# Four-layer residual GNN stack in raw Bass: one-hot matmul scatter, indirect-DMA gathers and hand-written semaphores

A Trainium2 kernel in raw Bass, reviewed for correctness before it was run.

## The reference

~~~python
import numpy as np
import jax
import jax.numpy as jnp
def _softmax(x, axis=-1):
    return jax.nn.softmax(x, axis=axis)
def _gelu(x):
    return jax.nn.gelu(x, approximate=True)
def _silu(x):
    return jax.nn.silu(x)
def _sigmoid(x):
    return jax.nn.sigmoid(x)
def _layernorm(x, axis=-1, eps=1e-05):
    m = jnp.mean(x, axis=axis, keepdims=True)
    v = jnp.var(x, axis=axis, keepdims=True)
    return (x - m) / jnp.sqrt(v + eps)
def _scatter_add(tgt, idx, src, axis=0):
    return tgt.at[idx].add(src)
def _segment_sum(src, seg, n):
    return jax.ops.segment_sum(src, seg, n)
kernel_name = 'mk_gnn_resnorm_d4_gnn_r32_76701a'
def setup_inputs(seed: int=0):
    np.random.seed(seed)
    _w = jnp.asarray
    def _rec_inputs():
        import jax
        import jax.numpy as jnp
        _gk = jax.random.key(seed)
        x = -0.0003713 + 1 * jax.random.normal(jax.random.fold_in(_gk, 1), (3125, 128), jnp.float32)
        src = jax.random.randint(jax.random.fold_in(_gk, 2), (100000,), 0, 3125, jnp.int32)
        dst = jax.random.randint(jax.random.fold_in(_gk, 3), (100000,), 0, 3125, jnp.int32)
        _o = jnp.argsort(dst, stable=True)
        src = src[_o]
        dst = dst[_o]
        edge_weight = jax.random.uniform(jax.random.fold_in(_gk, 13), (100000,), jnp.float32, 0.0, 1)
        return (x, src, dst, edge_weight)
    x, src, dst, edge_weight = _rec_inputs()
    def _L0_gnn_setup():
        import jax, jax.numpy as jnp
        import numpy as np
        N = 3125
        E = 100000
        D_IN = 128
        D_OUT = 128
        key = jax.random.key(seed)
        k1, k2, k3, k4, k5, k6 = jax.random.split(key, 6)
        x = jax.random.normal(k1, (N, D_IN), dtype=jnp.float32)
        edge_row = jax.random.randint(k2, (E,), 0, N)
        edge_col = jax.random.randint(k3, (E,), 0, N)
        edge_val = jax.random.uniform(k4, (E,), dtype=jnp.float32)
        stdv = 1.0 / np.sqrt(D_OUT)
        weight = jax.random.uniform(k5, (D_IN, D_OUT), dtype=jnp.float32, minval=-stdv, maxval=stdv)
        bias = jax.random.uniform(k6, (D_OUT,), dtype=jnp.float32, minval=-stdv, maxval=stdv)
        return {'x': x, 'edge_row': edge_row, 'edge_col': edge_col, 'edge_val': edge_val, 'weight': weight, 'bias': bias}
    _L0_gnn_all = _L0_gnn_setup()
    _L0_gnn_in = {k: v for k, v in _L0_gnn_all.items() if k in ('weight', 'bias')}
    del _L0_gnn_all
    def _L1_gnn_setup():
        import jax, jax.numpy as jnp
        import numpy as np
        N_NODES = 3125
        N_EDGES = 18750
        DIM = 128
        key = jax.random.key(seed)
        k = jax.random.split(key, 6)
        h = jax.random.normal(k[0], (N_NODES, DIM), dtype=jnp.float32)
        edge_index = jax.random.randint(k[1], (2, N_EDGES), 0, N_NODES, dtype=jnp.int64)
        s = 1.0 / np.sqrt(DIM)
        W_self = jax.random.normal(k[2], (DIM, DIM), dtype=jnp.float32) * s
        b_self = jax.random.normal(k[3], (DIM,), dtype=jnp.float32) * s
        W_nei = jax.random.normal(k[4], (DIM, DIM), dtype=jnp.float32) * s
        b_nei = jax.random.normal(k[5], (DIM,), dtype=jnp.float32) * s
        return {'h': h, 'edge_index': edge_index, 'W_self': W_self, 'b_self': b_self, 'W_nei': W_nei, 'b_nei': b_nei}
    _L1_gnn_all = _L1_gnn_setup()
    _L1_gnn_in = {k: v for k, v in _L1_gnn_all.items() if k in ('W_self', 'b_self', 'W_nei', 'b_nei')}
    del _L1_gnn_all
    def _L2_gnn_setup():
        import jax, jax.numpy as jnp
        import numpy as np
        N_NODES = 50000
        N_EDGES = 25000
        D_IN = 128
        D_EMB = 128
        D_HID = 2 * D_EMB
        key = jax.random.key(seed)
        ks = jax.random.split(key, 9)
        x = jax.random.normal(ks[0], (N_NODES, D_IN), dtype=jnp.float32)
        edge_index = jax.random.randint(ks[1], (2, N_EDGES), 0, N_NODES, dtype=jnp.int32)
        s = 1.0 / np.sqrt(D_IN)
        W_l = jax.random.uniform(ks[2], (D_IN, D_HID), jnp.float32, -s, s)
        b_l = jax.random.uniform(ks[3], (D_HID,), jnp.float32, -s, s)
        W_r = jax.random.uniform(ks[4], (D_IN, D_HID), jnp.float32, -s, s)
        sh = 1.0 / np.sqrt(D_HID)
        Wm1 = jax.random.uniform(ks[5], (D_HID, D_HID), jnp.float32, -sh, sh)
        bm1 = jax.random.uniform(ks[6], (D_HID,), jnp.float32, -sh, sh)
        Wm2 = jax.random.uniform(ks[7], (D_HID, D_EMB), jnp.float32, -sh, sh)
        bm2 = jax.random.uniform(ks[8], (D_EMB,), jnp.float32, -sh, sh)
        return {'x': x, 'edge_index': edge_index, 'W_l': W_l, 'b_l': b_l, 'W_r': W_r, 'Wm1': Wm1, 'bm1': bm1, 'Wm2': Wm2, 'bm2': bm2}
    _L2_gnn_all = _L2_gnn_setup()
    _L2_gnn_in = {k: v for k, v in _L2_gnn_all.items() if k in ('W_l', 'b_l', 'W_r', 'Wm1', 'bm1', 'Wm2', 'bm2')}
    del _L2_gnn_all
    def _L3_gnn_setup():
        import jax, jax.numpy as jnp
        import numpy as np
        ALPHA = 0.2
        LN_EPS = 1e-05
        N_NODES = 3125
        N_EDGES = 50000
        F_IN = 128
        F_OUT = 128
        key = jax.random.key(seed)
        k_x, k_e, k_w, k_a = jax.random.split(key, 4)
        x = jax.random.normal(k_x, (N_NODES, F_IN), dtype=jnp.float32)
        edge = jax.random.randint(k_e, (2, N_EDGES), 0, N_NODES, dtype=jnp.int64)
        std_w = 1.414 * np.sqrt(2.0 / (F_IN + F_OUT))
        W = jax.random.normal(k_w, (F_IN, F_OUT), dtype=jnp.float32) * std_w
        std_a = 1.414 * np.sqrt(2.0 / (1 + 2 * F_OUT))
        a = jax.random.normal(k_a, (2 * F_OUT,), dtype=jnp.float32) * std_a
        bias = jnp.zeros((F_OUT,), dtype=jnp.float32)
        gamma = jnp.ones((F_OUT,), dtype=jnp.float32)
        beta = jnp.zeros((F_OUT,), dtype=jnp.float32)
        return {'input': x, 'edge': edge, 'W': W, 'a': a, 'bias': bias, 'gamma': gamma, 'beta': beta}
    _L3_gnn_all = _L3_gnn_setup()
    _L3_gnn_in = {k: v for k, v in _L3_gnn_all.items() if k in ('W', 'a', 'bias', 'gamma', 'beta')}
    del _L3_gnn_all
    return {'x': x, 'src': src, 'dst': dst, 'edge_weight': edge_weight, 'L0_gnn_weight': _L0_gnn_in['weight'], 'L0_gnn_bias': _L0_gnn_in['bias'], 'L1_gnn_W_self': _L1_gnn_in['W_self'], 'L1_gnn_b_self': _L1_gnn_in['b_self'], 'L1_gnn_W_nei': _L1_gnn_in['W_nei'], 'L1_gnn_b_nei': _L1_gnn_in['b_nei'], 'L2_gnn_W_l': _L2_gnn_in['W_l'], 'L2_gnn_b_l': _L2_gnn_in['b_l'], 'L2_gnn_W_r': _L2_gnn_in['W_r'], 'L2_gnn_Wm1': _L2_gnn_in['Wm1'], 'L2_gnn_bm1': _L2_gnn_in['bm1'], 'L2_gnn_Wm2': _L2_gnn_in['Wm2'], 'L2_gnn_bm2': _L2_gnn_in['bm2'], 'L3_gnn_W': _L3_gnn_in['W'], 'L3_gnn_a': _L3_gnn_in['a'], 'L3_gnn_bias': _L3_gnn_in['bias'], 'L3_gnn_gamma': _L3_gnn_in['gamma'], 'L3_gnn_beta': _L3_gnn_in['beta']}
def reference(x, src, dst, edge_weight, L0_gnn_weight, L0_gnn_bias, L1_gnn_W_self, L1_gnn_b_self, L1_gnn_W_nei, L1_gnn_b_nei, L2_gnn_W_l, L2_gnn_b_l, L2_gnn_W_r, L2_gnn_Wm1, L2_gnn_bm1, L2_gnn_Wm2, L2_gnn_bm2, L3_gnn_W, L3_gnn_a, L3_gnn_bias, L3_gnn_gamma, L3_gnn_beta):
    import jax
    import jax.numpy as jnp
    def _L0_gnn_ref(x, edge_row, edge_col, edge_val, weight, bias):
        import jax, jax.numpy as jnp
        import numpy as np
        N = 3125
        E = 100000
        D_IN = 128
        D_OUT = 128
        support = x @ weight
        msgs = support[edge_col] * edge_val[:, None]
        out = jax.ops.segment_sum(msgs, edge_row, num_segments=N)
        return out + bias
    def _L1_gnn_ref(h, edge_index, W_self, b_self, W_nei, b_nei):
        import jax, jax.numpy as jnp
        import numpy as np
        N_NODES = 3125
        N_EDGES = 18750
        DIM = 128
        src, dst = (edge_index[0], edge_index[1])
        n = h.shape[0]
        msgs = h[src]
        agg = jax.ops.segment_sum(msgs, dst, num_segments=n)
        deg = jax.ops.segment_sum(jnp.ones_like(dst, dtype=h.dtype), dst, num_segments=n)
        deg = jnp.clip(deg, 1.0, None)[:, None]
        mean = agg / deg
        out = h @ W_self.T + b_self + mean @ W_nei.T + b_nei
        return jax.nn.relu(out)
    def _L2_gnn_ref(x, edge_index, W_l, b_l, W_r, Wm1, bm1, Wm2, bm2):
        import jax, jax.numpy as jnp
        import numpy as np
        N_NODES = 50000
        N_EDGES = 25000
        D_IN = 128
        D_EMB = 128
        D_HID = 2 * D_EMB
        n = x.shape[0]
        src, dst = (edge_index[0], edge_index[1])
        msg = x[src]
        agg_sum = jax.ops.segment_sum(msg, dst, num_segments=n)
        deg = jax.ops.segment_sum(jnp.ones((src.shape[0],), x.dtype), dst, num_segments=n)
        agg = agg_sum / jnp.maximum(deg, 1.0)[:, None]
        h = jax.nn.relu(agg @ W_l + x @ W_r + b_l)
        h = jax.nn.relu(h @ Wm1 + bm1)
        return h @ Wm2 + bm2
    def _L3_gnn_ref(input, edge, W, a, bias, gamma, beta):
        import jax, jax.numpy as jnp
        import numpy as np
        ALPHA = 0.2
        LN_EPS = 1e-05
        N_NODES = 3125
        N_EDGES = 50000
        F_IN = 128
        F_OUT = 128
        N = input.shape[0]
        F = W.shape[1]
        src, dst = (edge[0], edge[1])
        h = input @ W + bias
        s_src = h @ a[:F]
        s_dst = h @ a[F:]
        e = jax.nn.leaky_relu(s_src[src] + s_dst[dst], ALPHA)
        e = jnp.exp(e - jnp.max(e))
        rowsum = jax.ops.segment_sum(e, src, num_segments=N) + 1e-08
        h_prime = jax.ops.segment_sum(e[:, None] * h[dst], src, num_segments=N)
        h_prime = h_prime / rowsum[:, None]
        h_prime = h_prime + input
        mu = jnp.mean(h_prime, axis=-1, keepdims=True)
        var = jnp.var(h_prime, axis=-1, keepdims=True)
        h_norm = (h_prime - mu) / jnp.sqrt(var + LN_EPS) * gamma + beta
        return jax.nn.elu(h_norm)
    edge_index = jnp.stack([src, dst])
    x = _layernorm(x + _L0_gnn_ref(x, src, dst, edge_weight, L0_gnn_weight, L0_gnn_bias), axis=-1)
    x = _layernorm(x + _L1_gnn_ref(x, edge_index, L1_gnn_W_self, L1_gnn_b_self, L1_gnn_W_nei, L1_gnn_b_nei), axis=-1)
    x = _layernorm(x + _L2_gnn_ref(x, edge_index, L2_gnn_W_l, L2_gnn_b_l, L2_gnn_W_r, L2_gnn_Wm1, L2_gnn_bm1, L2_gnn_Wm2, L2_gnn_bm2), axis=-1)
    x = _layernorm(x + _L3_gnn_ref(x, edge_index, L3_gnn_W, L3_gnn_a, L3_gnn_bias, L3_gnn_gamma, L3_gnn_beta), axis=-1)
    return x
_drawn_inputs = setup_inputs
def setup_inputs(seed=0):
    import zlib
    import numpy as np
    out = dict(_drawn_inputs(seed))
    spreads = {'L3_gnn_bias': (0.0, 0.1), 'L3_gnn_gamma': (1.0, 0.2), 'L3_gnn_beta': (0.0, 0.1)}
    factors = {'L2_gnn_b_l': 6.994, 'L2_gnn_bm1': 3.501}
    for name, (base, spread) in spreads.items():
        noise = np.random.default_rng([zlib.crc32(name.encode()), seed]).standard_normal(out[name].shape)
        drawn = base * np.exp(spread * noise) if base else spread * noise
        out[name] = jnp.asarray(drawn.astype(out[name].dtype))
    for name, factor in factors.items():
        out[name] = (out[name] * factor).astype(out[name].dtype)
    return out
~~~

## The kernel

A first version; none has passed the check yet.

The kernel runs four graph layers (weighted sum, mean, two-matrix mean with an MLP, attention), each with a residual add and a layer norm, and keeps node features resident in SBUF. Each edge pass takes 800 chunks of 125 edges. GpSimd gathers rows from a DRAM table, VectorE builds a one-hot matrix and scaled messages, and TensorE accumulates message-transpose times one-hot into seven PSUM banks. Dense steps run as numbered rounds over seven column groups: `mm_done` announces a filled bank, and `ev_dve` or `ev_act` announces an emptied one. Attention uses a global maximum, aggregates before applying W3, and adds the bias back through the row sum.

~~~python
from contextlib import ExitStack
import concourse.bass as bass
from concourse import mybir
ALU = mybir.AluOpType
ACT = mybir.ActivationFunctionType
AX_X = mybir.AxisListType.X
F32 = mybir.dt.float32
I32 = mybir.dt.int32
RMAX = bass.bass_isa.ReduceOp.max
LN_EPS = 1e-5
ALPHA = 0.2
SUM_EPS = 1e-8
def gnn_stack(nc, x_in, src, dst, edge_weight, w0, b0, w_selfT, b_self, w_neiT, b_nei,
              w_l, b_l, w_r, wm1, bm1, wm2, bm2, w3, a3, b3, gamma, beta, out):
    N, D = x_in.shape
    E = src.shape[0]
    P = 125
    H = N // P
    EC = E // P
    QB = 4
    QW = QB * P
    GROUPS = [(q * QW, min(QW, N - q * QW)) for q in range(-(-N // QW))]
    NQ = len(GROUPS)
    BLOCKS = [list(range(q * QB, min(H, (q + 1) * QB))) for q in range(NQ)]
    assert H * P == N and EC * P == E and EC % 2 == 0 and D == 128
    HALVES = w_l.shape[1] // D
    with ExitStack() as ctx:
        def sb(name, shape, dt=F32):
            return ctx.enter_context(nc.sbuf_tensor(name, shape, dt))
        def sem(name):
            return ctx.enter_context(nc.semaphore(name))
        acc = ctx.enter_context(nc.psum_tensor("acc", [128, 8, 512], F32))
        x = sb("x", [P, H, D])
        xT = sb("xT", [128, N])
        aggT = sb("aggT", [128, N])
        normT = sb("normT", [128, N])
        yT = sb("yT", [128, N])
        hidden = sb("hidden", [128, HALVES, N])
        x3 = sb("x3", [P, H, D])
        hid2 = [aggT, yT]
        src_i = sb("src_i", [P, EC], I32)
        dst_i = sb("dst_i", [P, EC], I32)
        src_f = sb("src_f", [P, EC])
        dst_f = sb("dst_f", [P, EC])
        w_e = sb("w_e", [P, EC])
        ones_e = sb("ones_e", [P, EC])
        s_of = [sb("s_of_dst", [P, EC]), sb("s_of_src", [P, EC])]
        node_iota = sb("node_iota", [P, N])
        ident = sb("ident", [128, 128])
        ones = sb("ones", [128, 128])
        zeros = sb("zeros", [P, 512])
        eps = sb("eps", [128, 1])
        W0, WS, WN, W3 = sb("W0", [D, D]), sb("WS", [D, D]), sb("WN", [D, D]), sb("W3", [D, D])
        WL, WR = sb("WL", [D, HALVES * D]), sb("WR", [D, HALVES * D])
        WM1 = sb("WM1", [D, HALVES, HALVES * D])
        WM2 = sb("WM2", [D, HALVES, D])
        A3 = sb("A3", [D, 2])
        B0, BS, BN_, B3, G3, BE3, BM2 = (sb(n, [D, 1]) for n in ("B0", "BS", "BN", "B3", "G3", "BE3", "BM2"))
        BL, BM1 = sb("BL", [D, HALVES]), sb("BM1", [D, HALVES])
        gidx = [sb(f"gidx{s}", [P, 1], I32) for s in range(2)]
        rows = [sb(f"rows{s}", [P, D]) for s in range(2)]
        srow = [sb(f"srow{s}", [P, 2]) for s in range(2)]
        msg = [sb(f"msg{s}", [P, D]) for s in range(2)]
        onehot = [sb(f"onehot{s}", [P, N]) for s in range(2)]
        stats = sb("stats", [P, H, 6])
        mv = sb("mv", [P, H, 2])
        rstd = sb("rstd", [P, H])
        s_node = sb("s_node", [P, H, 2])
        z_e = sb("z_e", [P, EC])
        e_e = sb("e_e", [P, EC])
        pmax = sb("pmax", [P, 1])
        gmax = sb("gmax", [P, 1])
        tmp = sb("tmp", [128, QW])
        tmp2 = sb("tmp2", [128, QW])
        tables = [x_in] + [nc.dram_tensor(f"x{n}_tab", [N, D], F32, kind="Internal").ap() for n in (1, 2, 3)]
        s_table = nc.dram_tensor("s_tab", [N, 2], F32, kind="Internal").ap()
        loaded = sem("loaded")
        consts_ready = sem("consts_ready")
        dve_chain = sem("dve_chain")
        edges_ready = sem("edges_ready")
        gidx_ready = sem("gidx_ready")
        gathered = [sem(f"gathered{s}") for s in range(2)]
        sgathered = [sem(f"sgathered{s}") for s in range(2)]
        scol_done = sem("scol_done")
        msg_ready = sem("msg_ready")
        chunk_done = sem("chunk_done")
        scatter_done = sem("scatter_done")
        agg_out = sem("agg_out")
        mm_done = sem("mm_done")
        ev_dve = sem("ev_dve")
        ev_act = sem("ev_act")
        var_ready = sem("var_ready")
        std_ready = sem("std_ready")
        elu_in = sem("elu_in")
        elu_exp = sem("elu_exp")
        x_new = sem("x_new")
        table_ready = sem("table_ready")
        s_tab_ready = sem("s_tab_ready")
        exp_in = sem("exp_in")
        exp_out = sem("exp_out")
        max_in = sem("max_in")
        max_out = sem("max_out")
        out_ready = sem("out_ready")
        out_stored = sem("out_stored")
        ROUNDS = [("fwd0", ev_dve),
                  ("lin0", ev_dve), ("back0", ev_dve), ("fwd1", ev_dve),
                  ("lin1", ev_act), ("back1", ev_dve), ("fwd2", ev_dve),
                  ("l2h0", ev_act), ("l2h1", ev_act), ("l2m0", ev_act), ("l2m1", ev_act), ("l2o", ev_dve),
                  ("back2", ev_dve), ("fwd3", ev_dve),
                  ("h3", ev_dve), ("s3", ev_dve),
                  ("lin3", ev_dve), ("back3", ev_dve), ("fwd3n", ev_dve), ("back4", ev_dve)]
        NUMBER = {name: n for n, (name, _) in enumerate(ROUNDS)}
        def filled(name, q):
            return NQ * NUMBER[name] + q + 1
        def emptied(name, q):
            n = NUMBER[name]
            same = sum(1 for _, s in ROUNDS[:n] if s is ROUNDS[n][1])
            return ROUNDS[n][1], NQ * same + q + 1
        PASSES = ["agg0", "deg", "agg1", "agg2", "rowsum", "agg3"]
        GATHERS = [p for p in PASSES if p.startswith("agg")]
        NLOAD = 4
        loads = [(x[:], x_in.rearrange("(h p) d -> p h d", p=P)),
                 (src_i[:], src.rearrange("(p c) -> p c", p=P)),
                 (dst_i[:], dst.rearrange("(p c) -> p c", p=P)),
                 (w_e[:], edge_weight.rearrange("(p c) -> p c", p=P)),
                 (W0[:], w0), (WS[:], w_selfT), (WN[:], w_neiT), (W3[:], w3), (WL[:], w_l), (WR[:], w_r),
                 (WM1[:], wm1.rearrange("(k p) n -> p k n", p=D)),
                 (WM2[:], wm2.rearrange("(k p) n -> p k n", p=D)),
                 (A3[:], a3.rearrange("(k p) -> p k", p=D)),
                 (BL[:], b_l.rearrange("(k p) -> p k", p=D)),
                 (BM1[:], bm1.rearrange("(k p) -> p k", p=D)),
                 ] + [(t[:], v.rearrange("(p k) -> p k", k=1)) for t, v in
                      ((B0, b0), (BS, b_self), (BN_, b_nei), (B3, b3), (G3, gamma), (BE3, beta), (BM2, bm2))]
        block = ctx.enter_context(nc.Block())
        @block.sync
        def _(sp):
            with nc.allow_non_contiguous_dma(reason="a bias per feature: 128 short runs each"):
                for to, frm in loads:
                    sp.dma_start(to, frm).then_inc(loaded, 16)
            for layer in (1, 2, 3):
                sp.wait_ge(x_new, layer)
                sp.dma_start(tables[layer].rearrange("(h p) d -> p h d", p=P), x[:]).then_inc(table_ready, 16)
            sp.wait_ge(emptied("s3", NQ - 1)[0], emptied("s3", NQ - 1)[1])
            sp.dma_start(s_table.rearrange("(h p) k -> p h k", p=P), s_node[:]).then_inc(s_tab_ready, 16)
            sp.wait_ge(x_new, 4)
            sp.dma_start(out.rearrange("(h p) d -> p h d", p=P), x[:]).then_inc(out_stored, 16)
            sp.wait_ge(out_stored, 16)
            sp.wait_ge(table_ready, 48)
            sp.wait_ge(s_tab_ready, 16)
        @block.gpsimd
        def _(pool):
            nc.gpsimd.iota(node_iota[:], [[1, N]], base=0, channel_multiplier=0,
                           allow_small_or_imprecise_dtypes=True).then_inc(consts_ready, 1)
            nc.gpsimd.memset(ident[:], 0.0).then_inc(consts_ready, 1)
            pool.wait_ge(consts_ready, 2)
            nc.gpsimd.affine_select(out=ident[:], in_=ident[:], compare_op=ALU.not_equal, fill=1.0, base=0,
                                    pattern=[[-1, 128]], channel_multiplier=1).then_inc(consts_ready, 1)
            pool.wait_ge(loaded, 16 * len(loads))
            n_idx = [0]
            def gather_rows(name, idx, table):
                p, g = PASSES.index(name), GATHERS.index(name)
                with pool.Fori(0, EC // 2) as i:
                    for s in range(2):
                        pool.wait_ge(chunk_done, (EC + 2) * p + i * 2 + s + 1)
                        nc.gpsimd.tensor_copy(gidx[s][:], idx[:, bass.ds(i * 2 + s, 1)]).then_inc(gidx_ready, 1)
                        pool.wait_ge(gidx_ready, n_idx[0] + i * 2 + s + 1)
                        nc.gpsimd.indirect_dma_start(
                            out=rows[s][:], out_offset=None, in_=table,
                            in_offset=bass.IndirectOffsetOnAxis(gidx[s][:, 0:1], 0)).then_inc(gathered[s], 16)
                n_idx[0] += EC
            gather_rows("agg0", dst_i, tables[0])
            pool.wait_ge(table_ready, 16)
            gather_rows("agg1", src_i, tables[1])
            pool.wait_ge(table_ready, 32)
            gather_rows("agg2", src_i, tables[2])
            pool.wait_ge(s_tab_ready, 16)
            for k, idx in enumerate((dst_i, src_i)):
                with pool.Fori(0, EC // 2) as i:
                    for s in range(2):
                        pool.wait_ge(scol_done, EC * k + i * 2 + s + 1)
                        nc.gpsimd.tensor_copy(gidx[s][:], idx[:, bass.ds(i * 2 + s, 1)]).then_inc(gidx_ready, 1)
                        pool.wait_ge(gidx_ready, n_idx[0] + i * 2 + s + 1)
                        nc.gpsimd.indirect_dma_start(
                            out=srow[s][:], out_offset=None, in_=s_table,
                            in_offset=bass.IndirectOffsetOnAxis(gidx[s][:, 0:1], 0)).then_inc(sgathered[s], 16)
                n_idx[0] += EC
            pool.wait_ge(max_in, 1)
            nc.gpsimd.partition_all_reduce(gmax[:], pmax[:], P, RMAX).then_inc(max_out, 1)
            pool.wait_ge(table_ready, 48)
            gather_rows("agg3", dst_i, tables[3])
        @block.tensor
        def _(pe):
            def scatter(name):
                p = PASSES.index(name)
                for q, (c0, cw) in enumerate(GROUPS):
                    last = nc.tensor.matmul(acc[:, q, 0:cw], zeros[:, 0:D], zeros[:, 0:cw], start=True, stop=False)
                last.then_inc(chunk_done, 2)
                with pe.Fori(0, EC // 2) as i:
                    for s in range(2):
                        pe.wait_ge(msg_ready, EC * p + i * 2 + s + 1)
                        for q, (c0, cw) in enumerate(GROUPS):
                            last = nc.tensor.matmul(acc[:, q, 0:cw], msg[s][:], onehot[s][:, c0:c0 + cw],
                                                    start=False, stop=False)
                        last.then_inc(chunk_done, 1)
                for q, (c0, cw) in enumerate(GROUPS):
                    nc.tensor.matmul(acc[:, q, 0:cw], zeros[:, 0:D], zeros[:, 0:cw],
                                     start=False, stop=True).then_inc(scatter_done, 1)
            def fill(name, steps):
                before = ROUNDS[NUMBER[name] - 1][0] if NUMBER[name] else None
                for q, (c0, cw) in enumerate(GROUPS):
                    if before:
                        pe.wait_ge(*emptied(before, q))
                    steps(q, c0, cw).then_inc(mm_done, 1)
            def to_nodes(name, frm):
                def steps(q, c0, cw):
                    for j, b in enumerate(BLOCKS[q]):
                        last = nc.tensor.transpose(acc[0:P, q, j * D:(j + 1) * D], frm[:, b * P:(b + 1) * P], ident[:])
                    return last
                fill(name, steps)
            def to_features(name, frm):
                def steps(q, c0, cw):
                    for j, b in enumerate(BLOCKS[q]):
                        last = nc.tensor.transpose(acc[:, q, j * P:(j + 1) * P], frm[:, b, :], ident[0:P, 0:P])
                    return last
                fill(name, steps)
            def linear(name, terms):
                def steps(q, c0, cw):
                    for n, (w, v) in enumerate(terms):
                        last = nc.tensor.matmul(acc[:, q, 0:cw], w, v[:, c0:c0 + cw],
                                                start=(n == 0), stop=(n == len(terms) - 1))
                    return last
                fill(name, steps)
            pe.wait_ge(loaded, 16 * len(loads))
            pe.wait_ge(consts_ready, 3)
            pe.wait_ge(edges_ready, 1)
            to_features("fwd0", x)
            pe.wait_ge(*emptied("fwd0", NQ - 1))
            scatter("agg0")
            pe.wait_ge(agg_out, NQ)
            linear("lin0", [(W0[:], aggT)])
            to_nodes("back0", yT)
            to_features("fwd1", x)
            pe.wait_ge(*emptied("fwd1", NQ - 1))
            scatter("deg")
            pe.wait_ge(agg_out, 2 * NQ)
            scatter("agg1")
            pe.wait_ge(agg_out, 3 * NQ)
            linear("lin1", [(WS[:], xT), (WN[:], aggT)])
            pe.wait_ge(ev_act, NQ)
            pe.wait_ge(elu_in, NQ)
            to_nodes("back1", yT)
            to_features("fwd2", x)
            pe.wait_ge(*emptied("fwd2", NQ - 1))
            scatter("agg2")
            pe.wait_ge(agg_out, 4 * NQ)
            for k in range(HALVES):
                c = slice(k * D, (k + 1) * D)
                linear(f"l2h{k}", [(WL[:, c], aggT), (WR[:, c], xT)])
            for k in range(HALVES):
                c = slice(k * D, (k + 1) * D)
                linear(f"l2m{k}", [(WM1[:, j, c], hidden[:, j]) for j in range(HALVES)])
            linear("l2o", [(WM2[:, j, :], hid2[j]) for j in range(HALVES)])
            to_nodes("back2", yT)
            to_features("fwd3", x)
            linear("h3", [(W3[:], xT)])
            def node_terms(q, c0, cw):
                for j, b in enumerate(BLOCKS[q]):
                    last = nc.tensor.matmul(acc[0:P, q, 2 * j:2 * j + 2], hidden[:, 0, b * P:(b + 1) * P], A3[:],
                                            start=True, stop=True)
                return last
            fill("s3", node_terms)
            pe.wait_ge(*emptied("s3", NQ - 1))
            scatter("rowsum")
            pe.wait_ge(agg_out, 5 * NQ)
            scatter("agg3")
            pe.wait_ge(agg_out, 6 * NQ)
            linear("lin3", [(W3[:], aggT)])
            to_nodes("back3", yT)
            to_features("fwd3n", x3)
            to_nodes("back4", yT)
        @block.scalar
        def _(act):
            def roots(n):
                act.wait_ge(var_ready, n)
                nc.scalar.activation(rstd[:], mv[:, :, 1], ACT.Sqrt, bias=eps[0:P, :]).then_inc(std_ready, 1)
            def relus(name, to, bias):
                for q, (c0, cw) in enumerate(GROUPS):
                    act.wait_ge(mm_done, filled(name, q))
                    nc.scalar.activation(to[:, c0:c0 + cw], acc[:, q, 0:cw], ACT.Relu, bias=bias).then_inc(ev_act, 1)
            roots(1)
            relus("lin1", yT, BS[:])
            roots(2)
            for k in range(HALVES):
                relus(f"l2h{k}", hidden[:, k], BL[:, k:k + 1])
            for k in range(HALVES):
                relus(f"l2m{k}", hid2[k], BM1[:, k:k + 1])
            roots(3)
            act.wait_ge(exp_in, 1)
            nc.scalar.activation(e_e[:], z_e[:], ACT.Exp).then_inc(exp_out, 1)
            roots(4)
            for q, (c0, cw) in enumerate(GROUPS):
                act.wait_ge(elu_in, NQ + q + 1)
                nc.scalar.activation(tmp2[:, 0:cw], tmp[:, 0:cw], ACT.Exp).then_inc(elu_exp, 1)
            roots(5)
        @block.vector
        def _(dve):
            chain = [0]
            def link(ins):
                chain[0] += 1
                ins.then_inc(dve_chain, 1)
                dve.wait_ge(dve_chain, chain[0])
            def scatter(name, values, key, gather):
                p = PASSES.index(name)
                with dve.Fori(0, EC // 2) as i:
                    for s in range(2):
                        dve.wait_ge(chunk_done, (EC + 2) * p + i * 2 + s + 1)
                        nc.vector.tensor_scalar(onehot[s][:], node_iota[:], key[:, bass.ds(i * 2 + s, 1)], None,
                                                ALU.is_equal)
                        if gather:
                            dve.wait_ge(gathered[s], 16 * (EC // 2 * GATHERS.index(name)) + i * 16 + 16)
                        nc.vector.tensor_scalar(msg[s][:], rows[s][:] if gather else ones[0:P, :],
                                                values[:, bass.ds(i * 2 + s, 1)], None, ALU.mult
                                                ).then_inc(msg_ready, 1)
            def sums(name, to):
                p = PASSES.index(name)
                for q, (c0, cw) in enumerate(GROUPS):
                    dve.wait_ge(scatter_done, NQ * p + q + 1)
                    to(q, c0, cw).then_inc(agg_out, 1)
            def mean(q, c0, cw):
                return nc.vector.tensor_tensor(aggT[:, c0:c0 + cw], acc[:, q, 0:cw], normT[:, c0:c0 + cw], ALU.mult)
            def layer_norm(name, n, to):
                for q in range(NQ):
                    dve.wait_ge(mm_done, filled(name, q))
                    for j, b in enumerate(BLOCKS[q]):
                        last = nc.vector.bn_stats(stats[:, b, :], acc[0:P, q, j * D:(j + 1) * D])
                link(last)
                for b in range(H):
                    last = nc.vector.bn_aggr(mv[:, b, :], stats[:, b, :])
                last.then_inc(var_ready, 1)
                dve.wait_ge(std_ready, n)
                link(nc.vector.reciprocal(rstd[:], rstd[:]))
                for q in range(NQ):
                    for j, b in enumerate(BLOCKS[q]):
                        last = nc.vector.tensor_scalar(to[:, b, :], acc[0:P, q, j * D:(j + 1) * D], mv[:, b, 0:1],
                                                       rstd[:, b:b + 1], ALU.subtract, ALU.mult)
                    last.then_inc(ev_dve, 1)
                dve.wait_ge(*emptied(name, NQ - 1))
            def copies(name, to):
                for q, (c0, cw) in enumerate(GROUPS):
                    dve.wait_ge(mm_done, filled(name, q))
                    nc.vector.tensor_copy(to[:, c0:c0 + cw], acc[:, q, 0:cw]).then_inc(ev_dve, 1)
                dve.wait_ge(*emptied(name, NQ - 1))
            def add_x(name, bias):
                for q, (c0, cw) in enumerate(GROUPS):
                    dve.wait_ge(mm_done, filled(name, q))
                    nc.vector.scalar_tensor_tensor(out=yT[:, c0:c0 + cw], in0=acc[:, q, 0:cw], scalar=bias,
                                                   in1=xT[:, c0:c0 + cw], op0=ALU.add, op1=ALU.add).then_inc(ev_dve, 1)
            nc.vector.memset(ones[:], 1.0)
            nc.vector.memset(zeros[:], 0.0)
            nc.vector.memset(eps[:], LN_EPS)
            link(nc.vector.memset(ones_e[:], 1.0))
            dve.wait_ge(loaded, 16 * len(loads))
            dve.wait_ge(consts_ready, 3)
            nc.vector.tensor_copy(src_f[:], src_i[:])
            nc.vector.tensor_tensor(BS[:], BS[:], BN_[:], ALU.add)
            link(nc.vector.tensor_copy(dst_f[:], dst_i[:]))
            nc.vector.memset(tmp2[:, 0:1], 0.0).then_inc(edges_ready, 1)
            copies("fwd0", xT)
            scatter("agg0", w_e, src_f, True)
            sums("agg0", lambda q, c0, cw: nc.vector.tensor_copy(aggT[:, c0:c0 + cw], acc[:, q, 0:cw]))
            add_x("lin0", B0[:])
            layer_norm("back0", 1, x)
            link(nc.vector.memset(tmp2[:, 0:1], 0.0))
            nc.vector.memset(tmp2[:, 0:1], 0.0).then_inc(x_new, 1)
            copies("fwd1", xT)
            scatter("deg", ones_e, dst_f, False)
            sums("deg", lambda q, c0, cw: nc.vector.tensor_scalar(normT[:, c0:c0 + cw], acc[:, q, 0:cw], 1.0, None, ALU.max))
            dve.wait_ge(agg_out, 2 * NQ)
            link(nc.vector.reciprocal(normT[:], normT[:]))
            scatter("agg1", ones_e, dst_f, True)
            sums("agg1", mean)
            for q, (c0, cw) in enumerate(GROUPS):
                dve.wait_ge(*emptied("lin1", q))
                nc.vector.tensor_tensor(yT[:, c0:c0 + cw], yT[:, c0:c0 + cw], xT[:, c0:c0 + cw], ALU.add).then_inc(elu_in, 1)
            layer_norm("back1", 2, x)
            link(nc.vector.memset(tmp2[:, 0:1], 0.0))
            nc.vector.memset(tmp2[:, 0:1], 0.0).then_inc(x_new, 1)
            copies("fwd2", xT)
            scatter("agg2", ones_e, dst_f, True)
            sums("agg2", mean)
            add_x("l2o", BM2[:])
            layer_norm("back2", 3, x)
            link(nc.vector.memset(tmp2[:, 0:1], 0.0))
            nc.vector.memset(tmp2[:, 0:1], 0.0).then_inc(x_new, 1)
            copies("fwd3", xT)
            for q, (c0, cw) in enumerate(GROUPS):
                dve.wait_ge(mm_done, filled("h3", q))
                nc.vector.tensor_scalar(hidden[:, 0, c0:c0 + cw], acc[:, q, 0:cw], B3[:], None, ALU.add).then_inc(ev_dve, 1)
            for q in range(NQ):
                dve.wait_ge(mm_done, filled("s3", q))
                nb = len(BLOCKS[q])
                nc.vector.tensor_copy(s_node[:, q * QB:q * QB + nb, :].rearrange("p h k -> p (h k)"),
                                      acc[0:P, q, 0:2 * nb]).then_inc(ev_dve, 1)
            nc.vector.memset(tmp2[:, 0:1], 0.0).then_inc(scol_done, 2)
            for k in range(2):
                with dve.Fori(0, EC // 2) as i:
                    for s in range(2):
                        dve.wait_ge(sgathered[s], 16 * (EC // 2 * k) + i * 16 + 16)
                        nc.vector.tensor_copy(s_of[k][:, bass.ds(i * 2 + s, 1)], srow[s][:, 1 - k:2 - k]).then_inc(scol_done, 1)
            dve.wait_ge(scol_done, 2 * EC + 2)
            link(nc.vector.tensor_tensor(s_of[0][:], s_of[0][:], s_of[1][:], ALU.add))
            link(nc.vector.scalar_tensor_tensor(out=z_e[:], in0=s_of[0][:], scalar=ALPHA, in1=s_of[0][:],
                                                op0=ALU.mult, op1=ALU.max))
            nc.vector.tensor_reduce(pmax[:], z_e[:], AX_X, ALU.max).then_inc(max_in, 1)
            dve.wait_ge(max_out, 1)
            nc.vector.tensor_scalar(z_e[:], z_e[:], gmax[:], None, ALU.subtract).then_inc(exp_in, 1)
            dve.wait_ge(exp_out, 1)
            scatter("rowsum", e_e, src_f, False)
            sums("rowsum", lambda q, c0, cw: nc.vector.tensor_copy(normT[:, c0:c0 + cw], acc[:, q, 0:cw]))
            scatter("agg3", e_e, src_f, True)
            sums("agg3", lambda q, c0, cw: nc.vector.tensor_copy(aggT[:, c0:c0 + cw], acc[:, q, 0:cw]))
            for q, (c0, cw) in enumerate(GROUPS):
                c = slice(c0, c0 + cw)
                link(nc.vector.tensor_scalar(tmp[:, 0:cw], normT[:, c], SUM_EPS, None, ALU.add))
                link(nc.vector.reciprocal(tmp2[:, 0:cw], tmp[:, 0:cw]))
                dve.wait_ge(mm_done, filled("lin3", q))
                link(nc.vector.scalar_tensor_tensor(out=tmp[:, 0:cw], in0=normT[:, c], scalar=B3[:], in1=acc[:, q, 0:cw],
                                                    op0=ALU.mult, op1=ALU.add))
                link(nc.vector.tensor_tensor(tmp[:, 0:cw], tmp[:, 0:cw], tmp2[:, 0:cw], ALU.mult))
                nc.vector.tensor_tensor(yT[:, c], tmp[:, 0:cw], xT[:, c], ALU.add).then_inc(ev_dve, 1)
            layer_norm("back3", 4, x3)
            for q, (c0, cw) in enumerate(GROUPS):
                c = slice(c0, c0 + cw)
                dve.wait_ge(mm_done, filled("fwd3n", q))
                link(nc.vector.tensor_scalar(yT[:, c], acc[:, q, 0:cw], G3[:], BE3[:], ALU.mult, ALU.add))
                nc.vector.tensor_scalar(tmp[:, 0:cw], yT[:, c], 0.0, None, ALU.min).then_inc(elu_in, 1)
                dve.wait_ge(elu_exp, q + 1)
                link(nc.vector.scalar_tensor_tensor(out=tmp[:, 0:cw], in0=yT[:, c], scalar=0.0, in1=tmp2[:, 0:cw],
                                                    op0=ALU.max, op1=ALU.add))
                nc.vector.scalar_tensor_tensor(out=yT[:, c], in0=tmp[:, 0:cw], scalar=-1.0, in1=xT[:, c],
                                               op0=ALU.add, op1=ALU.add).then_inc(ev_dve, 1)
            layer_norm("back4", 5, x)
            link(nc.vector.memset(tmp2[:, 0:1], 0.0))
            nc.vector.memset(tmp2[:, 0:1], 0.0).then_inc(x_new, 1)
_INS = ["x", "src", "dst", "edge_weight", "L0_gnn_weight", "L0_gnn_bias", "L1_gnn_W_self", "L1_gnn_b_self",
        "L1_gnn_W_nei", "L1_gnn_b_nei", "L2_gnn_W_l", "L2_gnn_b_l", "L2_gnn_W_r", "L2_gnn_Wm1", "L2_gnn_bm1",
        "L2_gnn_Wm2", "L2_gnn_bm2", "L3_gnn_W", "L3_gnn_a", "L3_gnn_bias", "L3_gnn_gamma", "L3_gnn_beta"]
_TRANSPOSED = ("L1_gnn_W_self", "L1_gnn_W_nei")
def kernel(**inputs):
    import numpy as np
    import concourse.bacc as bacc
    from concourse.bass_utils import run_bass_kernel_spmd
    nc = bacc.Bacc("TRN2", target_bir_lowering=False, num_devices=1)
    arrays, args = {}, []
    for name in _INS:
        a = np.asarray(inputs[name])
        a = np.ascontiguousarray(a.T if name in _TRANSPOSED else a)
        arrays[f"in_{name}"] = a
        args.append(nc.dram_tensor(f"in_{name}", a.shape, mybir.dt.from_np(a.dtype), kind="ExternalInput").ap())
    out = nc.dram_tensor("out_x", inputs["x"].shape, F32, kind="ExternalOutput").ap()
    gnn_stack(nc, *args, out)
    r = run_bass_kernel_spmd(nc, [arrays], core_ids=[0])
    return r.results[0]["out_x"]
~~~

## The check

The check is the build for the chip, then a run in the instruction-level simulator with its race detector on. The run must end, and the outputs must be finite and agree with the reference within bounds. The ways it can end:

A. it passes
B. a data race: two accesses to the same memory (SBUF, PSUM or DRAM) that nothing orders, a PSUM bank conflict among them
C. a semaphore race: a wait that different increments can meet, or an increment or clear that is not ordered with a wait and can change what the wait sees
D. deadlock or hang: instructions wait on each other for ever, whether the build finds the cycle, the simulator stops, or the run times out
E. NaN or inf turns up in an output or on the way
F. wrong values: finite, but they differ from the reference by more than the check allows
G. a read of memory that was never written or still holds another tile's data, or an access out of bounds
H. the build refuses the kernel: no space, an operand or instruction that the hardware rules do not allow, or a check of the builder such as low-precision accumulation
I. the chip stops the program with an error

## The review, before the run

Sizes. N=3125 gives P=125, H=25, EC=800, and seven groups (six of 500 columns, one of 125). SBUF adds up to about 187.6 KB per partition, under the roughly 208 KiB usable. `acc` is the whole PSUM, and every matmul output stays inside bank q (at most 512 fp32).

Scatter passes. The zeroing matmuls add 2 to `chunk_done` and each chunk adds 1, so a pass adds 802, matching `(EC + 2) * p`. Chunk c waits for base+c+1, so c=0 and c=1 need only the zeroing and c=2 needs chunk 0 finished. That frees `onehot[s]`, `msg[s]`, `rows[s]` and `gidx[s]`, because the chain runs gather, `gathered[s]`, VectorE, `msg_ready`, TensorE, `chunk_done`. `msg_ready` counts all six passes. `gathered[s]` counts only the four gathering passes through `GATHERS.index(name)` and reaches 25600. Only one gather per semaphore is in flight. `gidx_ready` follows `n_idx`: 0, 800, 1600, 2400, 3200, 4000.

Score gathers. `scol_done` starts at 2, so gather c of pass k needs the copies through c-2. The final wait `2 * EC + 2` is exact. Column `1 - k` selects s_dst for `dst_i` and s_src for `src_i`, as the reference asks.

Rounds. TensorE, VectorE and ScalarE visit the names in `ROUNDS` order, seven increments each. `emptied` counts only rounds on the same semaphore. Scatter passes sit between rounds and are guarded by `emptied(..., NQ - 1)` before and `agg_out` after. `back1` also waits for `elu_in`, so it sees the residual add.

Reused buffers. `hid2 = [aggT, yT]`: ScalarE overwrites `aggT` only after `l2m0` fills, behind every `l2h1` read in TensorE order. `add_x("l2o")` overwrites `yT` group q after the matmul that read it. `x` is rewritten only after its table store was waited on by the Pool gather. `mv` and `rstd` go through `var_ready` and `std_ready`.

VectorE against itself. Read-after-write pairs have a `link`, another wait on VectorE's own increments (`agg_out`, `scol_done`, `ev_dve`) or a cross-engine round trip. The one adjacent pair without a wait is in the `lin3` loop. `nc.vector.tensor_tensor(yT[:, c], tmp[:, 0:cw], xT[:, c], ALU.add)` reads `tmp`, and the next group's `tensor_scalar(tmp[:, 0:cw], normT[:, c], ...)` writes it. This is write-after-read on one in-order engine. The Trainium skill's VectorE page reports stale results for same-engine read-after-write, and this is the opposite direction. A detector that demands a semaphore for every same-engine conflict would still report it. In the ELU loop the `link` on `yT` closes the same gap.

PSUM. Seven accumulations are open at once, each in its own bank, each begun by a `start=True` zero matmul that covers every column later added to. The packed transposes and the two-column `s3` products are single matmuls, so clearing neighbours' written-bits costs no data. Engines touching PSUM together are on different banks.

Deadlock. SP, Pool and ScalarE wait in the order in which VectorE and TensorE produce. `x_new` reaches 4 and `table_ready` reaches 48. No cycle found.

Numerics and layout. Node n = h*125+p is used in the loads, transposes and tables alike. One-hot keys are exact in fp32. Degree is clipped at 1 before the reciprocal. The row sum is far above 1e-8. The sum of e·(xW+b) is correctly rebuilt as aggW + rowsum·b. Layer norm adds eps before the root. ELU is max(y,0)+exp(min(y,0))−1. No uninitialised read found.

Builder risk. Three uses are unusual: a pointer scalar with a loop-register offset (`key[:, bass.ds(i * 2 + s, 1)]`), `partition_all_reduce` over 125 channels, and compute increments of 2. Nothing in the code shows that any of them is illegal.

Least trust: the unlinked `tmp` reuse in the `lin3` loop, then those builder rules.

Chances: A 52%, B 18%, C 3%, D 5%, E 2%, F 5%, G 2%, H 12%, I 1%.

Forecast: A

## The result

The version failed with a data race.

~~~text
RaceCondition: Single-core race (core 0)
WRITE(tmp) without proper synchronization with prior op READ(tmp) which is DVE instruction #11558, but this WRITE is only synchronized with DVE instructions through #11557.
Prior Instruction I-2008 : DVE TensorTensor wait:S[dve_chain]>=18 out=[dt.float32@yT_set:[[3125, 128], [1, 500]]] in=[dt.float32@tmp_set:[[500, 128], [1, 500]], dt.float32@xT_set:[[3125, 128], [1, 500]]] op=AluOpType.add  update:S[ev_dve]++1
Current Instruction I-2009 : DVE TensorScalarPtr out=[dt.float32@tmp_set:[[500, 128], [1, 500]]] in=[dt.float32@normT_set+500:[[3125, 128], [1, 500]], 0.00000001] op0=AluOpType.add reverse0=False op1=AluOpType.bypass reverse1=False apply_transpose=False is_tensor_scalar_addr=False is_scalar_tensor_tensor=False is_tensor_tensor_scan=False negate_second_output=False  update:S[dve_chain]++1
~~~

## The repair

A later version passed the same check. Against the failing version:

~~~diff
--- before.py
+++ after.py
@@ -69,6 +69,7 @@
         z_e = sb("z_e", [P, EC])
         e_e = sb("e_e", [P, EC])
         pmax = sb("pmax", [P, 1])
+        pause = sb("pause", [P, 1])
         gmax = sb("gmax", [P, 1])
         tmp = sb("tmp", [128, QW])
         tmp2 = sb("tmp2", [128, QW])
@@ -164,6 +165,7 @@
                         pool.wait_ge(chunk_done, (EC + 2) * p + i * 2 + s + 1)
                         nc.gpsimd.tensor_copy(gidx[s][:], idx[:, bass.ds(i * 2 + s, 1)]).then_inc(gidx_ready, 1)
                         pool.wait_ge(gidx_ready, n_idx[0] + i * 2 + s + 1)
+                        nc.gpsimd.tensor_tensor(pause[:], ident[0:P, 0:1], ident[0:P, 0:1], ALU.add)
                         nc.gpsimd.indirect_dma_start(
                             out=rows[s][:], out_offset=None, in_=table,
                             in_offset=bass.IndirectOffsetOnAxis(gidx[s][:, 0:1], 0)).then_inc(gathered[s], 16)
@@ -180,6 +182,7 @@
                         pool.wait_ge(scol_done, EC * k + i * 2 + s + 1)
                         nc.gpsimd.tensor_copy(gidx[s][:], idx[:, bass.ds(i * 2 + s, 1)]).then_inc(gidx_ready, 1)
                         pool.wait_ge(gidx_ready, n_idx[0] + i * 2 + s + 1)
+                        nc.gpsimd.tensor_tensor(pause[:], ident[0:P, 0:1], ident[0:P, 0:1], ALU.add)
                         nc.gpsimd.indirect_dma_start(
                             out=srow[s][:], out_offset=None, in_=s_table,
                             in_offset=bass.IndirectOffsetOnAxis(gidx[s][:, 0:1], 0)).then_inc(sgathered[s], 16)
@@ -428,6 +431,7 @@
                                                     op0=ALU.mult, op1=ALU.add))
                 link(nc.vector.tensor_tensor(tmp[:, 0:cw], tmp[:, 0:cw], tmp2[:, 0:cw], ALU.mult))
                 nc.vector.tensor_tensor(yT[:, c], tmp[:, 0:cw], xT[:, c], ALU.add).then_inc(ev_dve, 1)
+                dve.wait_ge(*emptied("lin3", q))
             layer_norm("back3", 4, x3)
             for q, (c0, cw) in enumerate(GROUPS):
                 c = slice(c0, c0 + cw)
@@ -439,6 +443,7 @@
                                                     op0=ALU.max, op1=ALU.add))
                 nc.vector.scalar_tensor_tensor(out=yT[:, c], in0=tmp[:, 0:cw], scalar=-1.0, in1=xT[:, c],
                                                op0=ALU.add, op1=ALU.add).then_inc(ev_dve, 1)
+                dve.wait_ge(*emptied("fwd3n", q))
             layer_norm("back4", 5, x)
             link(nc.vector.memset(tmp2[:, 0:1], 0.0))
             nc.vector.memset(tmp2[:, 0:1], 0.0).then_inc(x_new, 1)
~~~

## Which parts matter

Each of these was run through the same check:

- only the part of the repair at lines 72 to 72 (from `gmax = sb("gmax", [P, 1])`) of the failing version: failed with a data race, as before
- only the part of the repair at lines 431 to 431 (from `layer_norm("back3", 4, x3)`) of the failing version: passed the check
- only the part of the repair at lines 442 to 442 (from `layer_norm("back4", 5, x)`) of the failing version: failed with a data race, as before

## Why

The fault is in the `lin3` loop on VectorE, where the scratch tile `tmp` is used again in the next trip. Each trip ends with

`nc.vector.tensor_tensor(yT[:, c], tmp[:, 0:cw], xT[:, c], ALU.add).then_inc(ev_dve, 1)`

which reads `tmp`. The next trip starts with

`link(nc.vector.tensor_scalar(tmp[:, 0:cw], normT[:, c], SUM_EPS, None, ALU.add))`

which writes those columns again (the first 125 of them for the last, narrower group). The read increments `ev_dve`, and VectorE does not wait on `ev_dve` between the two. A `link` waits after its own instruction, so the one on the writer comes too late to order it behind the read.

The counts place the message on the first two groups. `dve_chain` stands at 2 after the setup and at 4 after `back0`. It is 5 after the memset before `x_new` and 6 after the reciprocal of `normT`. The `back1` norm and its memset bring it to 9, `back2` and its memset to 12, and the two steps that build `z_e` to 14. The four links of group 0 in `lin3` make 15 to 18.

The prior instruction carries `wait:S[dve_chain]>=18` and writes `yT` at offset 0, so it is the residual add of group 0. The current one reads `normT_set+500`, so it is the first step of group 1. The last wait VectorE has passed covers the multiply, the 18th link, which the message calls #11557. The add that follows it, #11558, is covered by nothing. The same pair recurs at each of the six group changes of the loop.

The line that removes the fault is

`dve.wait_ge(*emptied("lin3", q))`

at the end of the trip. Eleven earlier rounds count on `ev_dve`, seven increments each, so for q = 0 the wait is for 78. The 78th increment is the one on the reading add. VectorE therefore issues the next write to `tmp` only after that read has completed. This is a real ordering, not a way to hide the report. The run with this part alone passed, so it is sufficient for this check.

The twin line, `dve.wait_ge(*emptied("fwd3n", q))`, is not needed. Alone it still failed with a data race. In the ELU loop the first step of a trip writes new columns of `yT`, which the previous trip's final step does not touch. That step is linked before `tmp` is written again, and the wait on it also covers the final step issued earlier on the same engine. The passing run without this line agrees.

The `pause` tile and the two GpSimd adds that write it have nothing to do with this failure. The version with only the `lin3` wait has none of them and passed. The run of the part at line 72 failed as before. It is not stated whether that run also included the two adds, and no run shows what they are for.

## On a chip

Harm on a chip looks unlikely but is not measured. The Trainium skill's page "VectorE: DVE Perf Modes" measures stale results only when an instruction reads what the one before it wrote; here the order is reversed, and the page has the next instruction normally start only once the pipeline is empty, though it allows earlier starts. That the strict-FIFO engine would read `tmp` before the later write lands is an inference, and no chip run is shown.

## The review in hindsight

The review found the exact pair and chose another letter. It called the `tmp` reuse in the `lin3` loop "The one adjacent pair without a wait", quoted both sides and put it first under least trust. It even wrote that "A detector that demands a semaphore for every same-engine conflict would still report it."

The step that went wrong is the weight put on "This is write-after-read on one in-order engine." The statement is true, but the forecast treated program order on VectorE as enough, and it argued from what the chip might do when the check also includes a race detector. B then got 18 per cent and A 52.

The code gave a hint before any run. It guards VectorE against its own earlier work with waits, as in `link` and in `dve.wait_ge(*emptied(name, NQ - 1))` at the end of `copies` and `layer_norm`. The `lin3` trip end has no such wait, and nothing before the next write to `tmp` makes up for it. With the pair unordered by any semaphore value, the detector treated it as two accesses that nothing orders, which is B.

The claim that the `yT` link closes the same gap in the ELU loop was right. The run with only the `lin3` wait passed.

## What to carry to other kernels

When a loop reuses a single scratch tile on one engine, check the last reader of a trip against the first writer of the next, not only the writes and reads inside a trip. For this pair on VectorE the race detector did not accept program order as ordering. In the passing run it accepted a wait on an increment carried by the reader and, in the ELU loop, a wait on one carried by a later VectorE instruction. A wait placed after each write protects the next read and can leave the last read of the trip uncovered. If the reader already increments a semaphore, check whether a wait on that value can stand before the next write; here that wait was the part of the repair that made the run pass.
